# A change to a kernel

A Trainium2 kernel in raw Bass. Each change is traced through the code before it is run; then its result is given, and at the end why.

## The inputs

From the reference program:

~~~python
kernel_name = 'mk_gnn_preln_d4_gnn_r32_f04e7c'
~~~

The reference program's inputs, by name, type and shape:

~~~text
x: float32 [3125, 256]
src: int32 [50000]
dst: int32 [50000]
edge_attr_64: float32 [50000, 64]
edge_type_8: int32 [50000]
edge_weight: float32 [50000]
L0_gnn_weight: float32 [8, 256, 256]
L0_gnn_h_bias: float32 [256]
L0_gnn_loop_weight: float32 [256, 256]
L1_gnn_W1_self: float32 [256, 512]
L1_gnn_W1_neigh: float32 [256, 512]
L1_gnn_b1: float32 [512]
L1_gnn_W2_pool: float32 [512, 512]
L1_gnn_b2_pool: float32 [512]
L1_gnn_W2_self: float32 [512, 512]
L1_gnn_W2_neigh: float32 [512, 512]
L1_gnn_b2: float32 [512]
L1_gnn_W3_neigh: float32 [512, 512]
L1_gnn_b3: float32 [512]
L1_gnn_W4_self: float32 [512, 512]
L1_gnn_W4_neigh: float32 [512, 512]
L1_gnn_b4: float32 [512]
L1_gnn_W_fc: float32 [512, 256]
L1_gnn_b_fc: float32 [256]
L2_gnn_weight: float32 [256, 256]
L3_gnn_weight: float32 [320, 256]
L3_gnn_bias: float32 [256]
~~~

## The kernel

This version passes the check below. Parts that the changes do not touch are left out, as marked.

~~~python
from contextlib import ExitStack
import numpy as np
import concourse.bass as bass
from concourse import mybir
F32 = mybir.dt.float32
BF16 = mybir.dt.bfloat16
I32 = mybir.dt.int32
ALU = mybir.AluOpType
ACT = mybir.ActivationFunctionType
P = 128
UN = 5
def build_gnn(nc, x_in, src_in, dst_in, attr_in, type_in, weight_in,
# ... lines 13 to 15 left out
    N, D = x_in.shape
    (E,) = src_in.shape
    R = w0_in.shape[0]
    HID = w1s_in.shape[1]
    DE = attr_in.shape[1]
    T = 5 * (-(-N // (P * 5)))
    NP = T * P
    TI = T // UN
# ... lines 24 to 28 left out
    SPW = 32
    GB = 8
    ROUNDS = 2 * GB * (-(-(E // P + T) // (2 * GB)))
    RI = ROUNDS // (2 * GB)
# ... lines 33 to 35 left out
    RC = ROUNDS + CAP
    EP = max(p for p in range(1, P + 1) if E % p == 0)
    EC = E // EP
    HC = 40
# ... lines 40 to 44 left out
    KD, KH = D // P, HID // P
    HALVES = [(0, (T + 1) // 2), ((T + 1) // 2, T)]
    HW = HALVES[0][1] * P
    GATHERED = (0, 2, 5)
    PASS = {1: 0, "3b": 1, "3a": 2, 4: 3, 6: 4}
    BLOCKS = 2 * T
    NB = 4
# ... lines 52 to 54 left out
    with ExitStack() as ctx:
        def sb(name, shape, dt=F32):
            return ctx.enter_context(nc.sbuf_tensor(name, shape, dt))
        def sem(name):
            return ctx.enter_context(nc.semaphore(name))
        def sems(prefix, names):
            return {n: sem(f"{prefix}_{n}") for n in names.split()}
# ... lines 62 to 71 left out
        table_y = dram("table_y", [NP + 1, HID])
# ... lines 73 to 81 left out
        H = sb("H", [P, T, HID])
        G = sb("G", [P, GB, HID])
        attr_sum = sb("attr_sum", [P, T, DE])
        idx = sb("idx", [P, 2, RC], I32)
        wt = sb("wt", [P, RC])
        round_tile = sb("round_tile", [1, RC], I32)
        wreg = sb("wreg", [P, 3 * KH * HID])
        tile_in = sb("tile_in", [P, 2, HID])
# ... lines 90 to 95 left out
        row_sum = sb("row_sum", [P, T])
        neg_mean = sb("neg_mean", [P, T])
# ... lines 98 to 103 left out
        win_at = sb("win_at", [P, T], I32)
        attr_at = sb("attr_at", [P, T], I32)
        attr_lo = sb("attr_lo", [P, T])
        attr_hi = sb("attr_hi", [P, T])
        attr_atf = sb("attr_atf", [P, T])
        attr_last = sb("attr_last", [P, T])
        ones_row = sb("ones_row", [1, P])
        rdeg = sb("rdeg", [P, T])
        rdeg1 = sb("rdeg1", [P, T])
# ... lines 113 to 119 stand in the diff
        part_f = sb("part_f", [P, 1])
        ident = sb("ident", [P, P])
        small = sb("small", [P, 8, T])
        ends = sb("ends", [1, T], I32)
        small_i = sb("small_i", [P, 4, T + 1], I32)
        first_recs = sb("first_recs", [P, T, 3], I32)
# ... lines 126 to 149 left out
        ps_o = [ctx.enter_context(nc.psum_tensor(f"ps_o{i}", [P, HID], F32)) for i in range(5)]
        ps_m = ctx.enter_context(nc.psum_tensor("ps_m", [P, HID], F32))
        acc512 = acc[:, :].rearrange("p (t f) -> p t f", t=T)
        acc256 = acc[:, 0:T * D].rearrange("p (t f) -> p t f", t=T)
# ... lines 154 to 160 left out
        w_hp, w_y, w_v = fold
# ... lines 162 to 165 left out
        UPPER = T * D
# ... lines 167 to 186 left out
        def attr_win(t):
            at = KH * HID * (1 + t % 2)
# ... lines 189 to 216 left out
        def rest(n, i):
            at = (9600 if n in ("3a", "3b") else UPPER + UPPER // 2) + (i % 2) * UN * D
# ... lines 219 to 232 left out
        win_in = [sem(f"win_in{i}") for i in range(TI)]
        spb = sems("spb", "run dve window stored")
        ea = sems("ea", "in0 in1 step sum dve load window")
        fo = sems("fo", "turned lhs done out left right bias bcol")
        made = "in turned lhs mm"
        ab = sems("ab", "hot mm copied stored0 stored1")
        ds = sems("ds", "bias part1 rest part2 part3 used mm out rows sent")
        block_in = [sem(f"block_in{b}") for b in range(NB)]
        ranked = [sem(f"ranked{b}") for b in range(NB)]
        L = {"t0": sems("t0", f"{made} out kept sent0 sent1"), "tm": sems("tm", "kept"),
             "thp": sems("thp", f"{made} out"), "tv": sems("tv", f"{made} out"),
             "t2": sems("t2", f"in added moments centred turned lhs mm out"),
             "t3": sems("t3", "kept"), "ro": sems("ro", "turned lhs mm made out")}
# ... lines 246 to 252 stand in the diff
        dve_chain = sem("dve_chain")
        act_chain = sem("act_chain")
        ln_var = sem("ln_var")
        ln_std = sem("ln_std")
        ln_ready = sem("ln_ready")
        whole = sem("whole")
        PER_PASS = GB + ROUNDS
# ... lines 260 to 279 left out
        class Chain:
            def __init__(self, eng, s):
                self.eng, self.sem, self.base, self.n = eng, s, 0, 0
            def __call__(self, ins):
                ins.then_inc(self.sem, 1)
                self.n += 1
            def sync(self):
                self.eng.wait_ge(self.sem, self.base + self.n)
            def link(self, ins):
                self(ins)
                self.sync()
        def w(eng, s, v):
            if not isinstance(v, int) or v > 0:
                eng.wait_ge(s, v)
        def apart(eng):
            eng.nop(nofuse=True)
        def loop(eng, n, body, chain=None, first=0, head=1, tail=0):
            start = chain.n if chain else 0
            for i in range(first, first + head):
                body(i)
            done = chain.n if chain else 0
            per = (done - start) // head if chain else 0
            at = first + head
            if n - tail > at:
                with eng.Fori(at, n - tail) as i:
                    if chain:
                        chain.base, chain.n = (i - at) * per + done, 0
                    body(i)
                    if chain:
                        assert chain.n == per
                if chain:
                    chain.base, chain.n = 0, done + (n - tail - at) * per
            for i in range(n - tail, n):
                body(i)
# ... lines 314 to 319 left out
        def with_next(now, ahead=None, before=None):
            def body(i):
                for u in range(UN):
                    more = not is_last(i, u)
                    j, v = following(i, u)
                    if before and more:
                        before(j, v)
                    if ahead and more and v:
                        ahead(j, v)
                    now(i, u)
                    if ahead and more and not v:
                        ahead(j, v)
            return body
        def slot_sent(eng, ph, i, u):
            if not (isinstance(i, int) and i == 0):
                eng.wait_ge(sent[u], 16 * (SENDERS.index(ph) * TI + i))
# ... lines 336 to 339 left out
        def block_free(eng, k):
            if k % T == T - 1:
                eng.wait_ge(ds["mm"], k // BLOCKS * T + HALVES[k % BLOCKS // T][1])
# ... lines 343 to 352 left out
        def _(sp):
            for a, v in enumerate((dst_in, src_in, type_in)):
                sp.dma_start(edge_i[:, a, :], v.rearrange("(p c) -> p c", p=EP)).then_inc(ld["edges"], 16)
# ... lines 356 to 358 left out
            sp.dma_start(x[:, 0:FT, :], x_in[0:FT * P, :].rearrange("(t p) f -> p t f", p=P)).then_inc(ld["x"], 16)
            sp.wait_ge(ld["zero_x"], 1)
            sp.dma_start(x[0:N - FT * P, FT, :], x_in[FT * P:N, :]).then_inc(ld["x"], 16)
# ... lines 362 to 364 left out
            sp.dma_start(loopw, loop_in.rearrange("(k p) n -> p k n", p=P)).then_inc(ld["w0"], 16)
            sp.dma_start(biasA[:, 0:D], b0_in.rearrange("(a n) -> a n", a=1).to_broadcast([P, D]))\
                .then_inc(ld["w0"], 16)
            sp.wait_ge(pr["const"], 8)
            for table, width in ((table0, R * D), (table_h, D), (table_hp, HID), (table_y, HID),
                                 (table_g, D), (table_2, D), (table_3, D)):
                sp.dma_start(table[NP:NP + 1, :], zeros[0:1, 0:width]).then_inc(ld["zero"], 16)
            sp.dma_start(edge_rec[3 * E:3 * (E + CAP)].rearrange("(a n) -> a n", a=1),
                         zeros[0:1, 0:3 * CAP].bitcast(I32)).then_inc(ld["zero"], 16)
            sp.wait_ge(pr["hot"], 3)
            sp.dma_start(edge_rec[0:3 * E].rearrange("(p c) -> p c", p=EP), edge3.bitcast(I32)).then_inc(ld["zero"], 16)
            sp.wait_ge(pr["key"], 1)
            sp.dma_start(key_dram[:].rearrange("(h l) -> h l", l=P), hist[:, 4, :]).then_inc(ld["keys"], 16)
            sp.wait_ge(ld["keys"], 16)
            sp.dma_start(key_row, key_dram[:].rearrange("(a n) -> a n", a=1).to_broadcast([P, NP]))\
                .then_inc(ld["keys"], 16)
            sp.wait_ge(pr["placed"], 16 * T)
            sp.dma_start(recs[:, :, :], node_rec[:, :].rearrange("(t p) c -> p t c", p=P)).then_inc(ld["nodes"], 16)
            sp.dma_start(first_recs[:, :, :], node_rec[:, :].rearrange("(t p) c -> p t c", p=P)[0:1, :, :].to_broadcast([P, T, 3]))\
# ... lines 384 to 399 stand in the diff
                    sp.wait_ge(block_in[k % NB], 16 * (k // NB + 1))
                    sp.dma_start(adj_ranked[k // T][k % T * P:(k % T + 1) * P, :], adj_in[k % NB][:, 0:(z - a) * P])\
                        .then_inc(ranked[k % NB], 16)
            def adj_blocks(n):
                for b in range(NB):
                    sp.wait_ge(ranked[b], 16 * len(range(b, BLOCKS, NB)))
                sp.wait_ge(acc_done, (3 if n == 6 else 2) * PER_PASS)
                for hb, (a, z) in enumerate(HALVES):
                    for t in range(T):
                        k = PASS[n] * BLOCKS + hb * T + t
                        block_free(sp, k - NB)
                        sp.dma_start(adj_in[k % NB][:, 0:(z - a) * P], adj_ranked[hb][t * P:(t + 1) * P, :])\
                            .then_inc(ranked[k % NB], 16)
# ... lines 413 to 419 stand in the diff
                    rank_blocks()
                if n == 2:
                    sp.wait_ge(L["thp"]["mm"], T)
                    sp.dma_start(wl2[:, :, :], wl2_in.rearrange("(k p) n -> p k n", p=P)).then_inc(ld["l3"], 16)
                    sp.dma_start(wl3[:, 0:KD, :], wl3_in[0:D, :].rearrange("(k p) n -> p k n", p=P)).then_inc(ld["l3"], 16)
                    sp.dma_start(wl3[0:DE, KD, :], wl3_in[D:D + DE, :]).then_inc(ld["l3"], 16)
                    sp.dma_start(biasC[:, 0:D], bl3_in.rearrange("(a n) -> a n", a=1).to_broadcast([P, D]))\
# ... lines 427 to 431 left out
        def _(po):
# ... lines 433 to 435 left out
            po.memset(ident[:, :], 0.0).then_inc(pr["const"], 1)
# ... lines 437 to 440 left out
            po.affine_select(out=ident[:, :], in_=ident[:, :], compare_op=ALU.not_equal, fill=1.0,
# ... lines 442 to 445 left out
            for t in range(T):
                po.indirect_dma_start(out=node_rec[:, :], out_offset=bass.IndirectOffsetOnAxis(ap=pos_i[:, t:t + 1], axis=0),
                                      in_=node_rec_s[:, t, :], in_offset=None).then_inc(pr["placed"], 16)
            po.wait_ge(pr["nodes"], 1)
# ... lines 450 to 456 stand in the diff
            for t in range(T):
                po.wait_ge(L["t0"]["kept"], t + 1)
                po.indirect_dma_start(out=table_x[:, :], out_offset=bass.IndirectOffsetOnAxis(ap=pos_i[:, t:t + 1], axis=0),
                                      in_=x[:, t, :], in_offset=None).then_inc(pr["x"], 16)
            po.wait_ge(pr["flat"], TI)
            q_total = po.value_load(small_i[0:1, 3, 0:1], min_val=0, max_val=SPILLS)
            with po.If(q_total):
                with po.Fori(0, T) as t:
                    n = po.value_load(small_i[0:1, 1, bass.ds(t, 1)], min_val=0, max_val=SPILLS)
                    first = po.value_load(small_i[0:1, 2, bass.ds(t, 1)], min_val=0, max_val=SPILLS)
                    with po.If(n):
                        with po.Fori(0, n) as j:
                            q = nc.s_assert_within(po.snap(first + j), 0, SPILLS - 1, skip_runtime_bounds_check_because="the windows counted by this program are below their bound")
                            po.wait_ge(spb["dve"], 1 + SPB_PER * q + SPB_AT)
                            apart(po)
                            po.indirect_dma_start(out=sp_win[:, :], out_offset=None, in_=rec_row,
                                                  in_offset=bass.IndirectOffsetOnAxis(ap=sp_at[:, :], axis=1))\
                                .then_inc(spb["window"], 16)
                            po.wait_ge(spb["dve"], 1 + SPB_PER * q + SPB_PER)
# ... lines 476 to 486 stand in the diff
                k = hb * T + t
                a, z = HALVES[hb]
                if k >= NB:
                    block_free(po, k - NB)
                    po.wait_ge(ranked[k % NB], 16 * (k // NB))
                po.indirect_dma_start(out=adj_in[k % NB][:, 0:(z - a) * P], out_offset=None, in_=adj[hb][:, :],
                                      in_offset=bass.IndirectOffsetOnAxis(ap=node_of[:, t:t + 1], axis=0))\
                    .then_inc(block_in[k % NB], 16)
            def spilled_rows(n, table, width):
                S = SPL[n]
                with po.If(q_total):
                    if n in PASS:
# ... lines 499 to 501 left out
                        else:
                            po.wait_ge(ds["rows"], k * T)
                        for t in range(T):
                            po.indirect_dma_start(out=table, out_offset=bass.IndirectOffsetOnAxis(ap=node_of[:, t:t + 1], axis=0),
                                                  in_=H[:, t, 0:D], in_offset=None).then_inc(ds["sent"], 16)
                        po.wait_ge(ds["sent"], 16 * T * (k + 1))
                    with po.Fori(0, q_total) as q:
# ... lines 509 to 511 left out
                        with po.Fori(0, SPW) as j:
                            po.wait_ge(S["dve"], (q * SPW + j) * 2 + 2)
                            apart(po)
                            po.indirect_dma_start(out=sp_row[:, 0:width], out_offset=None, in_=table,
                                                  in_offset=bass.IndirectOffsetOnAxis(ap=sp_idx[:, :], axis=0))\
                                .then_inc(S["row"], 16)
                        po.wait_ge(S["dve"], (q + 1) * (2 * SPW) + 1)
                        apart(po)
# ... lines 520 to 539 stand in the diff
                    with po.Fori(0, q_total) as q:
                        po.wait_ge(ea["dve"], q * EA_PER + 1)
                        po.dma_start(sp_rec[:, :], spill[bass.ds(q, 1), :, :].rearrange("q p c -> p (q c)"))\
                            .then_inc(ea["load"], 16)
                        po.wait_ge(ea["dve"], q * EA_PER + 1 + EA_AT)
                        apart(po)
                        po.indirect_dma_start(out=sp_attr, out_offset=None, in_=attr_row,
                                              in_offset=bass.IndirectOffsetOnAxis(ap=sp_at[:, :], axis=1))\
                            .then_inc(ea["window"], 16)
            po.wait_ge(L["t0"]["sent0"], 16 * (UN + (T - UN) // 2))
            po.wait_ge(L["t0"]["sent1"], 16 * ((T - UN) // 2))
            gathers(0, table0[:, :].rearrange("n (r f) -> (n r) f", r=R), D)
            def out_degrees(tiles):
                for t in tiles:
                    po.indirect_dma_start(out=outdeg[:, t:t + 1], out_offset=None, in_=out_dram[:].rearrange("(n a) -> n a", a=1),
                                          in_offset=bass.IndirectOffsetOnAxis(ap=node_of[:, t:t + 1], axis=0))\
                        .then_inc(pr["out_in"], 16)
            def attributes(t):
                if t:
                    po.wait_ge(ea["sum"], max(t - 1, 1))
                po.indirect_dma_start(out=attr_win(t), out_offset=None, in_=attr_row,
                                      in_offset=bass.IndirectOffsetOnAxis(ap=attr_at[:, t:t + 1], axis=1))\
# ... lines 562 to 564 left out
            po.wait_ge(ab["stored0"], 16 * ((T + 1) // 2))
            po.wait_ge(ab["stored1"], 16 * (T // 2))
            po.wait_ge(acc_done, PER_PASS)
            for hb in range(2):
                for t in range(T):
# ... lines 570 to 578 stand in the diff
            spilled_rows(4, table_g[:, :], D)
            scatter("t2", table_2[:, :], lambda t: H[:, t, 0:D])
            out_degrees(range(2 * T // 3, T))
            gathers(5, table_2[:, :], D)
            spill_attributes()
            po.wait_ge(acc_done, 3 * PER_PASS)
            spilled_rows(6, table_3[:, :], D)
            scatter("ro", out, lambda t: acc256[:, t, :], bounds_check=N - 1, oob_is_err=False)
        @block.scalar
        def _(act):
# ... lines 589 to 592 left out
            def tile_turned(i, u, per=1):
                T_, s = i * UN + u, u % 2
                w(act, S["mm"], (T_ + 1 - lag(u)) * per)
                act.wait_ge(S["turned"], T_ + 1)
                act.activation(tile_T[:, s, :], ps_T[s][:, :], ACT.Copy).then_inc(S["lhs"], 1)
            def folded_in(n, tile):
# ... lines 599 to 605 stand in the diff
                with act.If(act_q_total):
                    act.wait_ge(whole, n + 1)
            roots(0)
            S = L["t0"]
            act.wait_ge(ln_ready, 1)
            def go_in(t, s, ago=2):
                w(act, S["turned"], t + 1 - ago)
                apart(act)
                act.activation(tile_in[:, s, 0:D], x[:, t, :], ACT.Relu, bias=nmr[:, bass.ds(t, 1)],
                               scale=rstd[:, bass.ds(t, 1)]).then_inc(S["in"], 1)
            def turned0(t, s, ago=2):
                w(act, S["mm"], (t + 1 - ago) * 5)
                act.wait_ge(S["turned"], t + 1)
                act.activation(tile_T[:, s, 0:D], ps_T[s][:, 0:D], ACT.Copy).then_inc(S["lhs"], 1)
            def rows_out(t, s, used):
                w(act, S[f"sent{s}"], used * 16)
                for c in range(4):
                    act.wait_ge(S["mm"], t * 5 + c + 1)
                    act.activation(stage[:, s, c * HID:(c + 1) * HID], ps_o[c][:, :], ACT.Copy).then_inc(S["out"], 1)
                act.wait_ge(S["mm"], t * 5 + 5)
                apart(act)
                act.activation(x[:, t, :], ps_o[4][:, 0:D], ACT.Copy).then_inc(S["kept"], 1)
                act.wait_ge(S["out"], t * 4 + 4)
                apart(act)
                act.dma_start(table0[bass.ds(t * P, P), :], stage[:, s, :]).then_inc(S[f"sent{s}"], 16)
# ... lines 631 to 653 left out
            for j, (t, half, window) in enumerate(STEPS):
# ... lines 655 to 665 left out
                if half:
                    hb = 0 if t < HALVES[0][1] else 1
                    at = (t - HALVES[hb][0]) * P
# ... lines 669 to 674 left out
            for a, v in enumerate((b1_in, b2_in, b3_in, b4_in)):
                act.dma_start(f_bcol[:, a, :], v.rearrange("(k p) -> p k", p=P), allow_slow_non_contiguous=True).then_inc(fo["bias"], 16)
            act.dma_start(f_row[0:1, 0, 0:D], bfc_in.rearrange("(a n) -> a n", a=1)).then_inc(fo["bias"], 16)
            act.dma_start(f_row[0:1, 1, :], bp_in.rearrange("(a n) -> a n", a=1)).then_inc(fo["bias"], 16)
            turned, done = 0, 0
            for n, (v, outs) in enumerate(FOLD):
                rows = v.shape[0]
                if n:
                    act.wait_ge(fo["turned"], turned)
                act.dma_start(f_left[:, 0:rows // P, :], v.rearrange("(m p) k -> p m k", p=P)).then_inc(fo["left"], 16)
                for k in range(KH):
# ... lines 686 to 688 left out
                    act.activation(f_leftT[:, k, 0:rows], ps_T[k % 2][:, 0:rows], ACT.Copy).then_inc(fo["lhs"], 1)
                    turned += 1
                for (_, dest, lo, width) in outs:
                    for m in range(rows // P):
                        done += 1
                        act.wait_ge(fo["done"], done)
                        act.activation(dest[:, m, lo:lo + width], ps_o[m][:, 0:width], ACT.Copy).then_inc(fo["out"], 1)
                if n in FOLD_BIAS:
# ... lines 697 to 699 left out
                    act.wait_ge(fo["bias"], 16 * 6)
# ... lines 701 to 706 left out
                    for dest in dests:
                        done += 1
                        act.wait_ge(fo["done"], done)
                        act.activation(dest[:, :], ps_m[:, :], ACT.Copy).then_inc(fo["out"], 1)
# ... lines 711 to 714 left out
            def rows_h(i):
                for u in range(UN):
                    T_ = i * UN + u
                    act.activation(H[:, T_, 0:D], x[:, T_, :], ACT.Relu, bias=nmr[:, T_:T_ + 1],
                                   scale=rstd[:, T_:T_ + 1]).then_inc(S["kept"], 1)
            def split(n, ready):
                d = PASS[n] * TI
                def second(i):
                    act.wait_ge(ds["rest"], d + i + 1)
                    act.activation(part(n, 1, slice(i * UN, (i + 1) * UN)), rest(n, i), ACT.Copy).then_inc(ds["part2"], 1)
                for i in range(TI):
                    ready(i)
                    some = slice(i * UN, (i + 1) * UN)
                    act.activation(part(n, 0, some), rows_of(n, some), ACT.Copy).then_inc(ds["part1"], 1)
# ... lines 729 to 731 left out
            def rows_h_kept(i):
                rows_h(i)
                act.wait_ge(L["tm"]["kept"], (i + 1) * UN)
# ... lines 735 to 742 left out
            def pool_turned(t):
                act.wait_ge(S["turned"], t + 1)
                act.activation(H[:, t, :], ps_T[t % 2][:, :], ACT.Copy).then_inc(S["lhs"], 1)
            def pool_out(t):
                act.wait_ge(S["mm"], t + 1)
                act.activation(acc512[:, POOL_AT[t], :], ps_o[t % 4][:, :], ACT.Relu).then_inc(S["out"], 1)
# ... lines 749 to 754 left out
                if t + 2 < T:
                    pool_in(t + 2)
                pool_out(t)
            S = L["tv"]
# ... lines 759 to 773 stand in the diff
            split("3a", lambda i: None)
            act.wait_ge(ds["mm"], T * (PASS["3a"] + 1))
            split(4, lambda i: act.wait_ge(ds["rows"], (i + 1) * UN))
            S = L["t2"]
            def evacuated2(t):
                act.wait_ge(S["mm"], t + 1)
                act.wait_ge(ln_ready, 3 + t)
                act.activation(H[:, t, 0:D], product_bank(t)[:, 0:D], ACT.Identity, scale=rstd[:, t:t + 1])\
                    .then_inc(S["out"], 1)
            for t in range(T):
# ... lines 784 to 787 left out
                act.activation(tile_T[:, t % 2, 0:D], turning_bank(t)[:, 0:D], ACT.Copy).then_inc(S["lhs"], 1)
# ... lines 789 to 791 left out
                    evacuated2(t)
            act.wait_ge(pr["norm"], 1)
            act.activation(normtmp[:, :, :], normtmp[:, :, :], ACT.Sqrt).then_inc(pr["norm"], 1)
            spilled(5)
# ... lines 796 to 817 stand in the diff
            for t in range(T):
                w(act, S["mm"], t - 1)
                act.wait_ge(S["turned"], t + 1)
                act.activation(tile_T[:, t % 2, 0:D], turning_bank(t)[:, 0:D], ACT.Copy).then_inc(S["lhs"], 1)
                act.activation(tile_T[0:DE, t % 2, D:D + P], turning_bank(t)[0:DE, D:D + P], ACT.Copy).then_inc(S["lhs"], 1)
        @block.tensor
        def _(pe):
            pe.wait_ge(pr["const"], 8)
            def turn(S, T_, s, widths, n_in=1):
                pe.wait_ge(S["in"], (T_ + 1) * n_in)
# ... lines 828 to 840 left out
            def multiply0(t, s):
# ... lines 842 to 851 left out
                pe.matmul(ps_o[4][:, 0:D], ident[:, :], x[:, t, :], start=False, stop=True).then_inc(S["mm"], 1)
# ... lines 853 to 875 left out
            pe.wait_ge(S["kept"], T)
# ... lines 877 to 899 left out
            for n, (v, outs) in enumerate(FOLD):
                rows = v.shape[0]
# ... lines 902 to 947 left out
            def pool():
# ... lines 949 to 958 left out
                pe.wait_ge(ds["bias"], 1)
                for t in range(T):
# ... lines 961 to 966 left out
                    for k in range(KH):
                        mm = pe.matmul(bank[:, :], H[:, t, k * P:(k + 1) * P], w_hp[:, k, :], start=False, stop=k == KH - 1)
                    mm.then_inc(S["mm"], 1)
                pe.wait_ge(S["out"], T)
            def pooled_and_y():
                S = L["tv"]
                def tile(i, u):
                    T_, s = i * UN + u, u % 2
# ... lines 975 to 981 stand in the diff
                    for k in range(KH):
                        mm = pe.matmul(ps_o[u][:, :], tile_T[:, s, k * P:(k + 1) * P], w_v[:, k, :], start=False, stop=k == KH - 1)
                    mm.then_inc(S["mm"], 1)
                for t in range(T):
                    tile(t // UN, t % UN)
                pe.wait_ge(S["out"], T)
            def product(ph, widths, weights, wide, lhs_per=1, n_in=1, row=None, add=None, free="out", ahead=True):
                S = L[ph]
# ... lines 990 to 992 left out
                def multiply(i, u):
                    T_, s = i * UN + u, u % 2
                    pe.wait_ge(S["lhs"], (T_ + 1) * lhs_per)
# ... lines 996 to 1037 left out
            def dense(n, after=None):
                d = PASS[n]
                for hb, (a, z) in enumerate(HALVES):
                    for s in range(T):
                        k = d * BLOCKS + hb * T + s
                        if hb == 0 and s % UN == 0:
                            pe.wait_ge(ds["part3"], d * TI + s // UN + 1)
                        pe.wait_ge((block_in if k < BLOCKS else ranked)[k % NB], 16 * (k // NB + 1))
# ... lines 1046 to 1082 left out
            dense(4, after_dense(L["t2"], PASS[4], turn2, multiply2))
            pe.wait_ge(L["t2"]["out"], T)
            def add_to_x(i, u):
                S = L["t2"]
# ... lines 1087 to 1094 stand in the diff
                w(pe, S["lhs"], 2 * free)
                for k in range(KD):
                    pe.transpose(bank[:, k * P:(k + 1) * P], acc256[:, t, k * P:(k + 1) * P], ident[:, :])
                return pe.transpose(bank[0:DE, D:D + P], attr_sum[:, t, :], ident[:, :])
            def multiply6(t, bank, free):
                S = L["ro"]
                pe.wait_ge(S["lhs"], 2 * (t + 1))
                w(pe, S["made"], free)
                for k, wide in enumerate([P] * KD + [DE]):
# ... lines 1104 to 1108 left out
        def _(ve):
# ... lines 1110 to 1113 left out
            ch(ve.tensor_copy(iota_f[:, :], iota_i[:, :]))
            ch(ve.tensor_copy(part_f[:, :], part_i[:, :]))
            ch(ve.tensor_copy(iota_b, iota_i[:, :]))
            ch(ve.memset(idx[:, 0, :], ZROW))
            ch(ve.memset(idx[:, 1, :], ZROW * R))
# ... lines 1119 to 1125 stand in the diff
            ch(ve.tensor_scalar(attr_last[:, :], cap_of[:, :], -1.0, float(E), ALU.mult, ALU.add))
            ch.link(ve.tensor_scalar(part_q[:, 0:1], part_i[:, :], 5, None, ALU.logical_shift_right))
            ch(ve.tensor_copy(part_qf[:, :], part_q[:, 0:1]))
            ve.wait_ge(ld["edges"], 64)
            for a in range(2):
# ... lines 1131 to 1137 left out
            ve.scalar_tensor_tensor(out=e3i[:, :, 1], in0=edge_i[:, 1, :], scalar=float(R), in1=edge_i[:, 2, :],
                                    op0=ALU.mult, op1=ALU.add).then_inc(pr["hot"], 1)
            ve.tensor_copy(e3[:, :, 2], edge_i[:, 3, :].bitcast(F32)).then_inc(pr["hot"], 1)
            def layer_norm(n):
# ... lines 1142 to 1152 left out
                ve.scalar_tensor_tensor(out=nmr[:, :], in0=mv[:, :, 0], scalar=-1.0, in1=rstd[:, :],
                                        op0=ALU.mult, op1=ALU.mult).then_inc(ln_ready, 1)
# ... lines 1155 to 1157 left out
            ve.tensor_scalar(loopw, loopw, HALF, None, ALU.mult).then_inc(ld["loopw"], 1)
            def hot(a, step, s):
                at = bass.ds(step * HC, HC)
# ... lines 1161 to 1190 left out
            for t in range(T):
                ch.link(ve.tensor_scalar(cmp_out, key_row, cols[:, 2, t:t + 1], None, ALU.is_gt, ALU.add,
                                         accum_out=pos_f[:, t:t + 1]))
# ... lines 1194 to 1202 left out
            ve.tensor_scalar(win_at[:, :], recs[:, :, 2], 3.0, None, ALU.mult).then_inc(pr["nodes"], 1)
            ch(ve.memset(small[:, 0, :], 1.0))
            ch(ve.tensor_copy(small[:, 6, :], first_recs[:, :, 1]))
            ch.link(ve.tensor_copy(top_deg[:, :], top_recs[:, :, 1]))
# ... lines 1207 to 1213 stand in the diff
            ch.link(ve.tensor_tensor(caps[:, :], caps[:, :], cap_of[:, :], ALU.min))
            ch(ve.tensor_tensor(degc[:, :], degf[:, :], caps[:, :], ALU.min))
            ch.link(ve.tensor_tensor(small[:, 7, :], small[:, 6, :], caps[:, :], ALU.subtract))
            ch.link(ve.tensor_scalar(small_i[:, 3, 0:T], small[:, 7, :], 0.0, float(SPW - 1), ALU.max, ALU.add))
            ch.link(ve.tensor_scalar(small_i[:, 1, 0:T], small_i[:, 3, 0:T], 5, None, ALU.logical_shift_right))
            ch.link(ve.tensor_copy(small[:, 4, :], small_i[:, 1, 0:T]))
            ch.link(ve.tensor_tensor_scan(small[:, 5, :], small[:, 0, :], small[:, 4, :], 0.0, ALU.mult, ALU.add))
# ... lines 1221 to 1228 stand in the diff
                some = bass.ds(i * UN, UN)
                rec = win[:, some, :].rearrange("p t (j c) -> p t j c", c=3)
                ch.link(ve.tensor_tensor(flat_in, iota_f[:, 0:CAP].unsqueeze(1).to_broadcast([P, UN, CAP]),
                                         bc(degc[:, some], CAP), ALU.is_lt))
                ch(ve.scalar_tensor_tensor(out=flat_row, in0=rec[:, :, :, 0], scalar=-float(ZROW),
                                           in1=flat_in, op0=ALU.add, op1=ALU.mult))
                ch(ve.scalar_tensor_tensor(out=flat_row0, in0=rec[:, :, :, 1], scalar=-float(ZROW * R),
                                           in1=flat_in, op0=ALU.add, op1=ALU.mult))
                ch.sync()
                ch(ve.tensor_scalar(slots_w[:, some, :], flat_row[:, :, 0:SLOTS], float(ZROW), None, ALU.add))
# ... lines 1239 to 1245 stand in the diff
                    weight = win[:, t, :].bitcast(F32).rearrange("p (j c) -> p j c", c=3)[:, :, 2]
                    ch(ve.tensor_tensor(wt[:, at], weight, flat_in[:, u, :], ALU.mult))
                    ch(ve.tensor_scalar(idx[:, 0, at], flat_row[:, u, :], float(ZROW), None, ALU.add))
                    ch(ve.tensor_scalar(idx[:, 1, at], flat_row0[:, u, :], float(ZROW * R), None, ALU.add))
                    ch(ve.tensor_copy(round_tile[0:1, at], sp_tile[0:1, bass.ds(t, 1)].to_broadcast([1, CAP])))
# ... lines 1251 to 1257 stand in the diff
            with ve.If(q_total):
                with ve.Fori(0, T) as t:
                    run = Chain(ve, spb["run"])
                    run.base = t * 2
                    run(ve.tensor_scalar(sp_run[:, 0:1], startf[:, bass.ds(t, 1)], caps[:, bass.ds(t, 1)], None, ALU.add))
                    run.link(ve.tensor_scalar(sp_run[:, 1:2], degf[:, bass.ds(t, 1)], caps[:, bass.ds(t, 1)], None, ALU.subtract))
                    apart(ve)
                    n = ve.value_load(small_i[0:1, 1, bass.ds(t, 1)], min_val=0, max_val=SPILLS)
# ... lines 1266 to 1300 left out
            def tile_turned(S, wide, last=None):
                def step(i, u):
                    T_, s = i * UN + u, u % 2
                    w(ve, S["mm"], T_ + 1 - lag(u))
                    ve.wait_ge(S["turned"], T_ + 1)
                    ve.tensor_copy(tile_T[:, s, 0:wide], ps_T[s][:, 0:wide]).then_inc(S["lhs"], 1)
                    if last:
                        ve.tensor_copy(tile_T[0:last, s, wide:wide + P], ps_T[s][0:last, wide:wide + P]).then_inc(S["lhs"], 1)
# ... lines 1309 to 1314 left out
            def spilled_rows(n, wide, kind, view):
                S = SPL[n]
                ve.memset(next(marks), 0.0).then_inc(S["dve"], 1)
                with ve.If(q_total):
                    with ve.Fori(0, q_total) as q:
# ... lines 1320 to 1322 left out
                        at = SPW if n == 0 else 0
                        with ve.Fori(0, SPW) as j:
                            m = q * SPW + j
                            ve.wait_ge(S["dve"], m * 2 + 1)
                            ve.tensor_copy(sp_idx[:, :], sp_rec[:, bass.ds(j + at, 1)]).then_inc(S["dve"], 1)
# ... lines 1328 to 1332 left out
            def rounds(n, wide, kind, beside=None, turns=0, between=None):
# ... lines 1334 to 1338 left out
                def body(i):
                    for h in range(2):
                        first = i * 2 * GB + h * GB
                        _, tiles = nc.values_load_multi_w_load_instructions(
                            round_tile[0:1, bass.ds(first, GB)], engines=[ve.engine], min_val=0, max_val=T - 1,
                            skip_runtime_bounds_check_because="the numbers of tiles, written by this program")
                        for u in range(GB):
                            ve.wait_ge(gather_in[h][u], (g * RI + i + 1) * 16)
                            ve.wait_ge(acc_done, first_round(n) + first + u)
                            fold_in(view, tiles[u], gathered(wide, h, u), wt[:, bass.ds(first + u, 1)], kind).then_inc(acc_done, 1)
# ... lines 1349 to 1356 left out
            def split(n):
                d = PASS[n] * TI
                def third(i):
                    ve.wait_ge(ds["part2"], d + i + 1)
                    ve.tensor_tensor(part(n, 2, slice(i * UN, (i + 1) * UN)), rest(n, i),
                                     part(n, 1, slice(i * UN, (i + 1) * UN)), ALU.subtract).then_inc(ds["part3"], 1)
                for i in range(TI):
# ... lines 1364 to 1367 left out
                    ve.tensor_tensor(rest(n, i), rows_of(n, some), part(n, 0, some), ALU.subtract).then_inc(ds["rest"], 1)
# ... lines 1369 to 1371 left out
            def collect(n, each=None, late=False):
                d = PASS[n] * T
                for t in range(T):
# ... lines 1375 to 1378 left out
                    elif n == 4:
                        ve.scalar_tensor_tensor(out=x[:, t, :], in0=dense_out(t), scalar=rdeg[:, t:t + 1], in1=x[:, t, :],
                                                op0=ALU.mult, op1=ALU.add).then_inc(ds["out"], 1)
                    elif n == 6:
                        ve.tensor_tensor(acc256[:, t, :], dense_out(t), acc256[:, t, :], ALU.add).then_inc(ds["out"], 1)
                    else:
                        ve.tensor_copy(acc256[:, t, :], dense_out(t)).then_inc(ds["out"], 1)
# ... lines 1386 to 1398 left out
            def slot_numbers():
                ve.wait_ge(ld["slots"], 64)
                ve.wait_ge(L["t0"]["mm"], 5 * T)
# ... lines 1402 to 1475 left out
            for a, row in enumerate((biasB, biasC)):
                rows = slice(0, 65)
# ... lines 1478 to 1486 left out
            ve.memset(next(marks), 0.0).then_inc(ds["bias"], 1)
            collect(1)
            spilled_rows(1, D, "sum", acc256)
            for u in range(UN):
                ve.wait_ge(sent[u], 16 * TI * (SENDERS.index("thp") + 1))
            rounds(2, HID, "max")
            ve.wait_ge(L["tv"]["in"], T)
            ch.link(ve.tensor_tensor(x[:, :, :], x[:, :, :], biasA[:, 0:D].unsqueeze(1).to_broadcast([P, T, D]), ALU.add))
            split("3b")
            for u in range(UN):
                ve.wait_ge(sent[u], 16 * TI * (SENDERS.index("tv") + 1))
# ... lines 1498 to 1503 left out
            for i in range(TI):
# ... lines 1505 to 1507 left out
                for t in range(i * UN, (i + 1) * UN):
                    ve.scalar_tensor_tensor(out=H[:, t, 0:D], in0=H[:, t, D:2 * D], scalar=rdeg1[:, t:t + 1],
                                            in1=biasA[:, D:2 * D], op0=ALU.mult, op1=ALU.add).then_inc(ds["rows"], 1)
# ... lines 1511 to 1534 left out
            def rows3():
                ve.wait_ge(L["t3"]["kept"], T)
                ve.tensor_scalar(std[:, :], squares[:, :], 1.0 / D, EPS, ALU.mult, ALU.add).then_inc(ln_var, 1)
# ... lines 1538 to 1540 left out
                for t in range(T):
                    ve.tensor_scalar(H[:, t, 0:D], acc256[:, t, :], rstd[:, t:t + 1], None, ALU.mult).then_inc(ds["rows"], 1)
                ve.wait_ge(ds["rows"], 2 * T)
# ... lines 1544 to 1583 left out
~~~

## The check

Each version is built for the chip and then run in the instruction-level simulator with its race detector on. The run must end, and the outputs must be finite and agree with the reference within bounds. A version can fail by a data race, a semaphore race, a deadlock, NaN or inf, wrong values, a read of memory that it has not written, or a refusal by the build. The simulator fills memory that was never written with NaN and refuses most reads of bytes that still belong to an earlier tile. The race detector takes semaphore waits and drains, with what follows from them, as order. Queue order serves between TensorE's matmuls and transposes, except in the row-tile case below; on another engine it does not order a compute instruction's write after an earlier compute instruction's read, whatever the distance. It also counts as data races, when nothing orders them, two engines on one PSUM bank and 32-partition quadrant, reads included; two matmuls from different row tiles of one tiling mode into one bank and quadrant; and two Pool instructions in which different Q7 cores both read or both write the same 16 partitions, the cores being counted from each operand's start partition. A wait on an engine's compute instruction covers its earlier compute instructions. Most reads of SBUF or PSUM bytes last written under another tensor's name are refused, padding included.

## Change 1, to the kernel above

~~~diff
--- before.py
+++ after.py
@@ -113,7 +113,6 @@
         norm_in = sb("norm_in", [P, T])
         norm_out = sb("norm_out", [P, T])
         normtmp = sb("normtmp", [P, 2, T])
-        slot_idx = sb("slot_idx", [P, 2, GB], I32)
         iota_i = sb("iota_i", [P, P], I32)
         iota_f = sb("iota_f", [P, P])
         part_i = sb("part_i", [P, 1], I32)
@@ -246,7 +245,6 @@
         SENDERS = "thp tv t2 ro".split()
         sent = [sem(f"sent{u}") for u in range(UN)]
         gather_in = [[sem(f"gather_in{h}_{u}") for u in range(GB)] for h in range(2)]
-        rows_in = [sem(f"rows_in{h}") for h in range(2)]
         acc_done = sem("acc_done")
         sp_row_in = sem("sp_row_in")
         SPL = [{**sems(f"spl{n}", "dve load"), "row": sp_row_in} for n in range(7)]
@@ -384,16 +382,6 @@
                 .then_inc(ld["nodes"], 16)
             sp.dma_start(top_recs[:, :, :], node_rec[0:TOPS, :].rearrange("(a t) c -> a t c", a=1).to_broadcast([P, TOPS, 3]))\
                 .then_inc(ld["nodes"], 16)
-            def row_numbers(n):
-                kind = 1 if n == 0 else 0
-                g = GATHERED.index(n)
-                def body(i):
-                    for h in range(2):
-                        for u in range(GB):
-                            w(sp, gather_in[h][u], (g * RI + i) * 16)
-                        sp.dma_start(slot_idx[:, h, :], idx[:, kind, bass.ds(i * 2 * GB + h * GB, GB)])\
-                            .then_inc(rows_in[h], 16)
-                loop(sp, RI, body)
             def rank_blocks():
                 for k in range(BLOCKS):
                     a, z = HALVES[k // T]
@@ -413,7 +401,6 @@
             sp.wait_ge(pr["flat"], TI)
             sp.dma_start(slots_dram[:, :], slots).then_inc(ld["slots_out"], 16)
             for n in GATHERED:
-                row_numbers(n)
                 if n == 0:
                     sp.wait_ge(pr["out_counts"], 1)
                     sp.dma_start(out_dram[:].rearrange("(h l) -> h l", l=P), src_counts).then_inc(pr["out_stored"], 16)
@@ -450,7 +437,7 @@
             po.wait_ge(ld["zero"], 16 * 9)
             rec_row = edge_rec[:].rearrange("(a n) -> a n", a=1)
             attr_row = attr_in.rearrange("(a n) c -> a (n c)", a=1)
-            for t in range(T):
+            for t in reversed(range(T)):
                 po.indirect_dma_start(out=win[:, t, :], out_offset=None, in_=rec_row,
                                       in_offset=bass.IndirectOffsetOnAxis(ap=win_at[:, t:t + 1], axis=1))\
                     .then_inc(win_in[t // UN], 16)
@@ -476,11 +463,11 @@
                             po.dma_start(spill[bass.ds(q, 1), :, :].rearrange("q p c -> p (q c)"), sp_rec[:, :])\
                                 .then_inc(spb["stored"], 16)
                             po.wait_ge(spb["stored"], q * 16 + 16)
-            def scatter(ph, table, rows, **bound):
-                for t in range(T):
-                    po.wait_ge(L[ph]["out"], t + 1)
+            def scatter(ph, table, rows, order=range(T), **bound):
+                for k, t in enumerate(order):
+                    po.wait_ge(L[ph]["out"], k + 1)
                     po.indirect_dma_start(out=table, out_offset=bass.IndirectOffsetOnAxis(ap=node_of[:, t:t + 1], axis=0),
-                                          in_=rows(t), in_offset=None, **bound).then_inc(sent[t % UN], 16)
+                                          in_=rows(t), in_offset=None, **bound).then_inc(sent[k % UN], 16)
                 for u in range(UN):
                     po.wait_ge(sent[u], 16 * TI * (SENDERS.index(ph) + 1))
             def adj_block(hb, t):
@@ -520,20 +507,19 @@
                         po.inc_swdge_sem([S["row"]], [16 * SPW], mode="sub")
             def gathers(n, table, width):
                 g = GATHERED.index(n)
-                def body(i):
+                kind = 1 if n == 0 else 0
+                for i in range(RI):
                     for h in range(2):
-                        po.wait_ge(rows_in[h], (g * RI + i + 1) * 16)
                         for u in range(GB):
-                            if width == HID or isinstance(i, int) and i == 0:
+                            if width == HID or i == 0:
                                 po.wait_ge(acc_done, g * PER_PASS + i * 2 * GB + h * GB + u + 1 if width == HID
                                            else g * PER_PASS + (GB if h else u + 1))
                             else:
                                 po.wait_ge(acc_done, g * PER_PASS + (i - 1) * 2 * GB + h * GB + u + 1 + GB)
-                            apart(po)
+                            r = (2 * i + h) * GB + u
                             po.indirect_dma_start(out=gathered(width, h, u), out_offset=None, in_=table,
-                                                  in_offset=bass.IndirectOffsetOnAxis(ap=slot_idx[:, h, u:u + 1], axis=0))\
+                                                  in_offset=bass.IndirectOffsetOnAxis(ap=idx[:, kind, r:r + 1], axis=0))\
                                 .then_inc(gather_in[h][u], 16)
-                loop(po, RI, body)
                 spilled_rows(n, table, width)
             def spill_attributes():
                 with po.If(q_total):
@@ -570,9 +556,11 @@
                     adj_block(hb, t)
             spilled_rows(1, table_h[:, :], D)
             scatter("thp", table_hp[:, :], lambda t: acc512[:, POOL_AT[t], :])
+            for b in range(NB):
+                po.wait_ge(ranked[b], 16 * len(range(b, BLOCKS, NB)))
             gathers(2, table_hp[:, :], HID)
             po.wait_ge(acc_done, 2 * PER_PASS)
-            scatter("tv", table_y[:, :], lambda t: H[:, t, :])
+            scatter("tv", table_y[:, :], lambda t: H[:, t, :], reversed(range(T)))
             for t in range(T):
                 attributes(t)
             spilled_rows(3, table_y[:, :], HID)
@@ -599,7 +587,7 @@
                 if n in PASS:
                     act.wait_ge(ds["out"], PASS[n] * T + tile + 1)
                     return
-                last = act.value_load(ends[0:1, bass.ds(tile, 1)], min_val=1, max_val=ROUNDS)
+                last = act.value_load(ends[0:1, tile:tile + 1], min_val=1, max_val=ROUNDS)
                 act.wait_ge(acc_done, first_round(n) + last)
                 apart(act)
             def spilled(n):
@@ -759,15 +747,16 @@
             spilled(2)
             def max_tile(i, u):
                 T_, s = i * UN + u, u % 2
-                folded_in(2, T_)
+                t = T - 1 - T_
+                folded_in(2, t)
                 w(act, S["turned"], T_ + 1 - lag(u))
-                apart(act)
-                act.activation(tile_in[:, s, :], acc512[:, T_, :], ACT.Copy).then_inc(S["in"], 1)
+                act.activation(tile_in[:, s, :], acc512[:, t, :], ACT.Copy).then_inc(S["in"], 1)
                 tile_turned(i, u)
                 act.wait_ge(S["mm"], T_ + 1)
-                apart(act)
-                act.activation(H[:, T_, :], ps_o[u][:, :], ACT.Copy).then_inc(S["out"], 1)
-            loop(act, TI, with_next(max_tile))
+                act.activation(H[:, t, :], ps_o[u][:, :], ACT.Copy).then_inc(S["out"], 1)
+            body = with_next(max_tile)
+            for i in range(TI):
+                body(i)
             act.wait_ge(L["tv"]["out"], T)
             split("3b", lambda i: None)
             act.wait_ge(ds["mm"], T * (PASS["3b"] + 1))
@@ -796,22 +785,25 @@
             def tile3(i, u):
                 S = L["t2"]
                 T_, s = i * UN + u, u % 2
-                at = bass.ds(T_, 1)
-                folded_in(5, T_)
-                act.activation(tile_in[:, s, 0:D], acc256[:, T_, :], ACT.Relu).then_inc(S["in"], 1)
+                t = T - 1 - T_
+                at = slice(t, t + 1)
+                folded_in(5, t)
+                act.activation(tile_in[:, s, 0:D], acc256[:, t, :], ACT.Relu).then_inc(S["in"], 1)
                 act.wait_ge(S["added"], T_ + 1)
                 apart(act)
-                act.activation(x[:, T_, :], ps_o[u][:, 0:D], ACT.Copy, accum_out=row_sum[:, at]).then_inc(S["moments"], 1)
+                act.activation(x[:, t, :], ps_o[u][:, 0:D], ACT.Copy, accum_out=row_sum[:, at]).then_inc(S["moments"], 1)
                 act.wait_ge(S["moments"], T_ * 3 + 1)
                 apart(act)
                 act.activation(neg_mean[:, at], row_sum[:, at], ACT.Identity, scale=-1.0 / D).then_inc(S["moments"], 1)
                 act.wait_ge(S["moments"], T_ * 3 + 2)
                 apart(act)
-                act.activation(tile_in[:, s, D:2 * D], x[:, T_, :], ACT.Square, bias=neg_mean[:, at],
+                act.activation(tile_in[:, s, D:2 * D], x[:, t, :], ACT.Square, bias=neg_mean[:, at],
                                accum_out=squares[:, at]).then_inc(S["moments"], 1)
                 S = L["t3"]
-                act.activation(acc256[:, T_, :], x[:, T_, :], ACT.Relu, bias=neg_mean[:, bass.ds(T_, 1)]).then_inc(S["kept"], 1)
-            loop(act, TI, with_next(tile3))
+                act.activation(acc256[:, t, :], x[:, t, :], ACT.Relu, bias=neg_mean[:, at]).then_inc(S["kept"], 1)
+            body = with_next(tile3)
+            for i in range(TI):
+                body(i)
             roots(2 + T)
             split(6, lambda i: act.wait_ge(ds["rows"], T + (i + 1) * UN))
             S = L["ro"]
@@ -975,7 +967,7 @@
                     w(pe, S["out"], T_ + 1 - UN)
                     pe.matmul(ps_o[u][:, :], ones_b[:, :], bias_parts[:, 1, :], start=True, stop=False)
                     for k in range(KH):
-                        pe.matmul(ps_o[u][:, :], H[:, T_, k * P:(k + 1) * P], w_y[:, k, :], start=False, stop=False)
+                        pe.matmul(ps_o[u][:, :], H[:, T - 1 - T_, k * P:(k + 1) * P], w_y[:, k, :], start=False, stop=False)
                     w(pe, S["lhs"], T_ + 1 - lag(u))
                     turn(S, T_, s, [P] * KH)
                     pe.wait_ge(S["lhs"], T_ + 1)
@@ -1087,8 +1079,10 @@
                 T_, s = i * UN + u, u % 2
                 pe.wait_ge(S["in"], T_ + 1)
                 pe.matmul(ps_o[u][:, 0:D], ident[:, :], tile_in[:, s, 0:D], start=True, stop=False)
-                pe.matmul(ps_o[u][:, 0:D], ident[:, :], x[:, T_, :], start=False, stop=True).then_inc(S["added"], 1)
-            loop(pe, TI, with_next(add_to_x))
+                pe.matmul(ps_o[u][:, 0:D], ident[:, :], x[:, T - 1 - T_, :], start=False, stop=True).then_inc(S["added"], 1)
+            body = with_next(add_to_x)
+            for i in range(TI):
+                body(i)
             def turn6(t, bank, free):
                 S = L["ro"]
                 pe.wait_ge(ds["out"], PASS[6] * T + t + 1)
@@ -1119,7 +1113,7 @@
             ch(ve.memset(wt[:, :], 0.0))
             ch(ve.memset(bias_parts[:, :, :], 0.0))
             ch(ve.memset(ones_b[:, :], 1.0))
-            ch(ve.memset(round_tile[:, :], T - 1))
+            ch(ve.memset(round_tile[:, :], 0))
             ch(ve.memset(attr_sum[:, :, :], 0.0))
             ch.link(ve.memset(cap_of[:, :], float(SLOTS)))
             ch.link(ve.memset(cap_of[:, 0:1], float(CAP)))
@@ -1207,7 +1201,7 @@
             ch.link(ve.tensor_reduce(small[:, 6, 0:1], top_deg[:, :], mybir.AxisListType.X, ALU.max))
             ch.link(ve.tensor_tensor(small[:, 1, :], small[:, 6, :], cap_of[:, :], ALU.min))
             ch.link(ve.tensor_tensor_scan(small[:, 2, :], small[:, 0, :], small[:, 1, :], 0.0, ALU.mult, ALU.add))
-            ch.link(ve.tensor_tensor(small[:, 3, :], small[:, 2, :], small[:, 1, :], ALU.subtract))
+            ch.link(ve.tensor_scalar(small[:, 3, :], small[:, 2, :], -1.0, small[:, 2, T - 1:T], ALU.mult, ALU.add))
             ch(ve.tensor_scalar(small_i[:, 0, 0:T], small[:, 3, :], float(ROUNDS), None, ALU.min))
             ch.link(ve.tensor_scalar(caps[:, :], small[:, 3, :], -1.0, float(ROUNDS), ALU.mult, ALU.add))
             ch.link(ve.tensor_scalar(caps[:, :], caps[:, :], 0.0, None, ALU.max))
@@ -1221,8 +1215,9 @@
             ch(ve.tensor_tensor(small_i[:, 2, 0:T], small[:, 5, :], small[:, 4, :], ALU.subtract))
             ch.link(ve.tensor_copy(small_i[:, 3, 0:1], small[:, 5, T - 1:T]))
             ch(ve.tensor_copy(sp_tile[:, :], iota_f[:, 0:T]))
-            ch.link(ve.tensor_scalar(ends[:, :], small[0:1, 2, :], float(ROUNDS), None, ALU.min))
-            ch.link(ve.memset(ends[:, T - 1:T], ROUNDS))
+            ch.link(ve.tensor_tensor(small[0:1, 7, :], small[0:1, 3, :], small[0:1, 1, :], ALU.add))
+            ch.link(ve.tensor_scalar(ends[:, :], small[0:1, 7, :], float(ROUNDS), 1.0, ALU.min, ALU.max))
+            ch.link(ve.memset(ends[:, 0:1], ROUNDS))
             ch.link(ve.memset(slots_w[:, T, :], ZROW))
             def flatten(i):
                 ve.wait_ge(win_in[i], 16 * UN)
@@ -1239,7 +1234,7 @@
                 if i == 0:
                     ch(ve.tensor_scalar(slots_w[:, T, 0:CAP - SLOTS], flat_row[:, 0, SLOTS:CAP], float(ZROW), None, ALU.add))
                 apart(ve)
-                for u in range(UN):
+                for u in reversed(range(UN)):
                     t = i * UN + u
                     off = ve.value_load(small_i[0:1, 0, bass.ds(t, 1)], min_val=0, max_val=ROUNDS)
                     at = bass.ds(off, CAP)
@@ -1251,7 +1246,7 @@
                     ch.sync()
                     apart(ve)
                 ve.memset(mask[:, 1, :], 0.0).then_inc(pr["flat"], 1)
-            for i in range(TI):
+            for i in reversed(range(TI)):
                 flatten(i)
             ve.memset(next(marks), 0.0).then_inc(spb["dve"], 1)
             q_total = ve.value_load(small_i[0:1, 3, 0:1], min_val=0, max_val=SPILLS)
~~~

### Trace

1. Hunks in order.
   - `slot_idx` and `rows_in` go, and so does SP's `row_numbers` with its call.
   - Pool loads `win` in descending t.
   - `scatter` gains `order`, waits `k + 1` and counts on `sent[k % UN]`.
   - `gathers` is unrolled and takes its offsets from `idx[:, kind, r:r + 1]`.
   - Pool waits on `ranked[b]` before `gathers(2)`, and the "tv" scatter is reversed.
   - `folded_in` slices `ends` statically.
   - `max_tile`, `tile3`, the H operand of `pooled_and_y` and `add_to_x` use t = T-1-T_ in Python loops.
   - `round_tile` fills with 0, `small[:, 3]` becomes total minus inclusive sum, `ends` is rebuilt, and the flatten order is reversed.

2. Layout. With sizes s[t] in `small[:, 1]` and inclusive sums in `small[:, 2]`, the new `small[:, 3, t]` is -sum(0..t) + total = sum(t+1..T-1). For sizes 5, 3, 2 the inclusive sums are 5, 8, 10 and the offsets 5, 2, 0. The last tile stands first and tile 0 last. The second scalar is an fp32 [P, 1] operand beside an immediate. The Trainium skill's page on DVE scalar operands describes an immediate as fp32 whatever the other scalar's dtype, so the two kinds may stand together. Its bytes come from the linked scan before it, and its quadrant is that of `in0`.

3. Does a CAP-wide write destroy a neighbour? Flatten runs i = TI-1..0 and u = 4..0, so t descends and the offset rises. In the example tile 2 writes [0, CAP), tile 1 [2, 2+CAP), tile 0 [5, 5+CAP). Each later write replaces the excess of the one before. `ch.sync()` after each u orders the overlaps. The largest offset is ROUNDS, so the write ends at ROUNDS + CAP = RC, in bounds. Past tile 0's CAP the fills remain: weight 0, ZROW, tile 0.

4. Zero-sized and truncated tiles. If s[T-1] = 0, its numbers at offset 0 are all overwritten by the next tile. `caps` is max(ROUNDS - offset, 0), capped by `cap_of`, so a truncated tile gets the remaining rounds. Tile 0 now absorbs a shortage. For sorted tiles the sum is at most CAP + E/P against ROUNDS of at least E/P + T. Spill windows cover what is over. `SPILLS` is on a left-out line, so its bound cannot be formed, but the printed arithmetic shows no excess.

5. `ends`: `small[0:1, 7]` = offset + size, clamped to 1..ROUNDS, then entry 0 is set to ROUNDS. In the example the ends are ROUNDS, 5, 2. Row 7 held degree minus caps, whose reader `small_i[:, 3]` came earlier and was linked, so the overwrite is ordered. `ends[T-1]` could be 0 without the clamp, and `min_val=1` is met through `ALU.max`. Padding rounds fold into tile 0, whose reader waits for ROUNDS. No tile is read before its last fold.

6. `win` loads. Each `win_in[i]` gets five increments of 16, and flatten waits for `16 * UN` on its own i. Flatten(TI-1) waits first and its loads are issued first. The `if i == 0` copy of the long rows into `slots_w[:, T]` now comes in the last flatten, after the linked fill with ZROW. `pr["flat"]` still reaches TI.

7. Gathers. Who orders the new reads of `idx`? Pool passes `po.wait_ge(pr["flat"], TI)` first. The increment is on a Vector instruction behind each `ch.sync()`, so all `idx` writes are covered. Index r: i=0,h=0,u=0 gives 0; i=1,h=1,u=2 gives 26; last is 16·RI-1 = ROUNDS-1. `kind` is 1 for n = 0 only, as in the removed code.

8. Does losing `rows_in` lose protection of the gather buffers? For D width, i=1,h=0,u=0 waits for g·PER_PASS + 1 + GB, the fold of round 0, which last used that buffer. For HID width, round r waits for r + 1, which with the GB leading increments covers the fold of r - 8. The fold itself waited on `gather_in`, so write after write is ordered too. `slot_idx` no longer exists to be overwritten under a running DMA.

9. SP is now less throttled. Its `rank_blocks` needs `block_in`, issued by Pool after `acc_done` PER_PASS. The `wl2`, `wl3` and `biasC` loads wait on `L["thp"]["mm"]` = T. Pool's attribute windows use `wreg` slots 1 and 2. The places of `wl2` and `wl3` are on left-out lines; the thp wait is what frees w_hp. `biasC` was used for the bias parts before `ds["bias"]`, for which PE waits before thp, so that read is closed. `adj_blocks` keeps its own waits on `ranked` and `acc_done`.

10. Added Pool wait on `ranked`. With NB=4, each b gets len(range(b, BLOCKS, 4)) increments of 16, exactly what `rank_blocks` gives. These depend on Pool blocks issued earlier, so no cycle forms. Further increments on `ranked` come only after `acc_done` of at least 2·PER_PASS, which requires gathers(2), behind this wait. No other increment can satisfy it. It also replaces the order that SP gave when `row_numbers(2)` stood behind `rank_blocks`.

11. tv phase. At T_=0 ACT waits for tile T-1, copies `acc512[:, T-1]`, and PE uses `H[:, T-1]` with it. ACT writes `H[:, T-1]` after `mm` 1, so PE's read is over. At T_=T-1 both use tile 0. `scatter` takes k=0,t=T-1 after `out` 1 and ends with k=T-1,t=0 after `out` T. Each `sent[u]` gets TI increments, in the slot sequence T_ had before, so senders' totals agree. The removed `apart` nops stood before addresses held in registers, now immediates.

12. tile3 phase. `x`, `row_sum`, `neg_mean`, `squares` and `acc256` all use t, and PE adds `x[:, T-1-T_]` in the same step. ACT overwrites x only after `added` T_+1. `tile_in[s]` is rewritten two tiles later, after that same wait. `moments` thresholds 3·T_+1 and +2 are unchanged. Row readers wait for `kept` = T, so the order inside does not matter.

13. No `folded_in(0, ...)` caller is printed. A static slice with a Python tile is plain. Waiting for a tile's own end is right in any visiting order, and the folding does not visibly depend on ACT. A cycle through `beside` or `between` in hidden lines cannot be shown.

14. Weighing. No printed line yields a failure. The riskiest new access is the gather's direct read of `idx`, closed by the `pr["flat"]` wait; next is the earlier weight load, closed by the thp `mm` wait. Reversal agrees in flatten, ends, ACT, PE and scatter. The forecast is a pass.

Verdict before the run: it passes the check (chance of passing: 82 in 100).

### Result

The version passed the check.

## Why change 1 passed

A near version failed with a data race:

~~~text
RaceCondition: Single-core race (core 0)
WRITE(G) without proper synchronization with prior op READ(G) that updates ranked0 to 208, but this WRITE only waited on ranked0 >= 192. Both are SDMA packets (numbered per (queue, engine) ring, over the whole run, in the order their producers registered them): prior is packets on HWDGE queue of SP (qSPDynamicHW) engines 0,1,2,3,4,5,6,7,8,9,10,11,12,13,14,15 (#80 on engine 0); current is packets on SWDGE queue 0 (qPoolDynamic) engines 0,1,2,3,4,5,6,7,8,9,10,11,12,13,14,15 (#582 on engine 0): different DMA queues, and nothing but a waited semaphore orders packets across queues. Remedy: wait the [cut]
[cut]
~~~

From that version to this one:

~~~diff
--- before.py
+++ after.py
@@ -557,4 +557,6 @@
             spilled_rows(1, table_h[:, :], D)
             scatter("thp", table_hp[:, :], lambda t: acc512[:, POOL_AT[t], :])
+            for b in range(NB):
+                po.wait_ge(ranked[b], 16 * len(range(b, BLOCKS, NB)))
             gathers(2, table_hp[:, :], HID)
             po.wait_ge(acc_done, 2 * PER_PASS)
~~~

The likeliest break was a `gathers(2)` write into G. The message shows SP packets still reading G when their completion raises `ranked0` to 208, so ranking blocks lie in G; the `adj_in` allocation is not printed.

208 is 16·13. The formula `len(range(b, BLOCKS, NB))` gives 13 for b = 0 when T = 25 and BLOCKS = 50. The last block on that semaphore is k = 48. Before loading it, `adj_block` waits on that semaphore only for `16 * (k // NB)` = 192, the earlier store. Nothing in the near version made Pool wait for the store of block 48 itself. The `acc_done` waits concern folds, not this SP read.

The added loop waits for 208 on `ranked0` and each other semaphore's full count before the gathers. The rule, stated by the message, is that only a waited semaphore orders packets across queues. The Trainium skill's DMA page agrees that the full increment is the proof of completion.

In the old kernel Pool waited on `rows_in`, raised by SP transfers queued behind `rank_blocks`. The same page calls each engine's increment a strongly ordered write, landing after that engine's earlier writes. With all 16 engines in both transfers, this likely covered the ranking stores.

On a chip. No chip run of this version is shown, and a pass in the simulator leaves that open.

The trace in hindsight. The forecast was right. Step 10 decided it: the new wait matches the ranking counts and "replaces the order that SP gave when row_numbers(2) stood behind rank_blocks". It did not name G as the memory at stake. Step 8 is incomplete: it closed the gather buffers on `acc_done` alone, and the near version had those waits and still raced. Step 14 ranked the `idx` read as riskiest, while the run points at G. Steps 4, 9 and 13 leaned on left-out lines: the `SPILLS` bound, the placing of `wl2` and `wl3`, and what runs in `beside` or `between`. The pass settles these for the simulated inputs only.

To carry over. When a helper transfer and its semaphore are removed, list what else their queue position ordered, especially earlier DMA reads of a buffer the consumer will overwrite. A wait for the previous use of a block does not cover its last use.
